# A change to a kernel

A Trainium2 kernel in raw Bass. Each change is traced through the code before it is run; then its result is given, and at the end why.

## The inputs

From the reference program:

~~~python
kernel_name = 'mk_adaln_d2_jaxref_r8_1da97c'
~~~

The reference program's inputs, by name, type and shape:

~~~text
L0_attn_x: float32 [8, 256, 128]
L0_attn_Wq: float32 [128, 128]
L0_attn_bq: float32 [128]
L0_attn_Wk: float32 [128, 128]
L0_attn_bk: float32 [128]
L0_attn_Wv: float32 [128, 128]
L0_attn_bv: float32 [128]
L0_attn_Wo: float32 [128, 128]
L0_attn_bo: float32 [128]
L0_ffn_router_w: float32 [16, 128]
L0_ffn_gate_up_proj: float32 [16, 128, 256]
L0_ffn_down_proj: float32 [16, 128, 128]
L0_ffn_shared_gate_w: float32 [512, 128]
L0_ffn_shared_up_w: float32 [512, 128]
L0_ffn_shared_down_w: float32 [128, 512]
L0_c: float32 [8, 128]
L0_wmod: float32 [128, 768]
L1_attn_W_Q: float32 [128, 128]
L1_attn_W_K: float32 [128, 128]
L1_attn_W_V: float32 [128, 128]
L1_attn_W_O: float32 [128, 128]
L1_ffn_w_gate: float32 [352, 128]
L1_ffn_w_up: float32 [352, 128]
L1_ffn_w_down: float32 [128, 352]
L1_c: float32 [8, 128]
L1_wmod: float32 [128, 768]
~~~

## The kernel

This version passes the check below. Parts that the changes do not touch are left out, as marked.

~~~python
from contextlib import ExitStack
import concourse.bass as bass
from concourse import mybir
ALU = mybir.AluOpType
ACT = mybir.ActivationFunctionType
AX_X = mybir.AxisListType.X
F32 = mybir.dt.float32
BF16 = mybir.dt.bfloat16
I32 = mybir.dt.int32
U32 = mybir.dt.uint32
ds = bass.ds
P = 128
NB, SEQ = 8, 256
TPB = SEQ // P
NT = NB * TPB
# ... lines 16 to 29 left out
E, F = 16, 128
SF = 512
# ... lines 32 to 37 left out
QB = 16
# ... lines 39 to 44 left out
def build(nc, x_in, ct_in, wmod_in, wattn0_in, bcol_in, brow_in, wattn1_in, router_in, wsh_in, wshd_in,
          wgu_in, wdn_in, ffn_up_in, ffn_down_in, out):
    with ExitStack() as ctx:
        def sb(name, shape, dt=F32):
            return ctx.enter_context(nc.sbuf_tensor(name, shape, dt))
        def sem(name):
            return ctx.enter_context(nc.semaphore(name))
# ... lines 52 to 63 left out
        ident = sb("ident", [P, P])
# ... lines 65 to 69 left out
        weights = sb("weights", [P, 16 + 2 * SF + SF + E * 3 * F])
        w_router = weights[:, 0:E]
        w_sh = weights[:, 16:16 + 2 * SF].rearrange("p (a f) -> p a f", a=2)
        w_shd = weights[:, 1040:1040 + SF].rearrange("p (f e) -> p f e", f=FT)
        w_gu = weights[:, 1552:1552 + 2 * E * F].rearrange("p (n f) -> p n f", n=E)
        w_dn = weights[:, 5648:5648 + E * F].rearrange("p (n e) -> p n e", n=E)
        zeros = sb("zeros", [P, 512])
        arena = sb("arena", [P, ARENA])
# ... lines 78 to 80 left out
            def take(self, n, dt=F32):
                words = n if dt in (F32, I32, U32) else (n + 1) // 2
                a = arena[:, self.at:self.at + words]
                self.at += words
                assert self.at <= ARENA, self.at
                return a if dt == F32 else a.bitcast(dt)
        ps = ctx.enter_context(nc.psum_tensor("ps", [P, 8, 512], F32))
        ps_nat = [ps[:, i, :] for i in (0, 1)]
        ps_t = [ps[:, 2:4, :].rearrange("p a n -> p (a n)"),
                ps[:, 4:6, :].rearrange("p a n -> p (a n)")]
        ps_pv, ps_m = ps[:, 6, :], ps[:, 7, :]
# ... lines 92 to 96 left out
        part = [[r.take(NPART * 512, BF16).rearrange("p (i t) -> p i t", i=NPART) for _ in range(2)]
                for _ in range(2)]
        full = [[r.take(512) for _ in range(2)] for _ in range(2)]
        rest = [[r.take(512) for _ in range(2)] for _ in range(2)]
        STACKS_AT = r.at
        stack_q = [r.take(H * SEQ, BF16).rearrange("p (h t) -> p h t", h=H) for _ in range(2)]
        stack_k = [r.take(H * SEQ, BF16).rearrange("p (h t) -> p h t", h=H) for _ in range(2)]
        STACKS_END = r.at
        v_nat = r.take(NT * P).rearrange("p (t e) -> p t e", t=NT)
        v_aug = [r.take(TPB * H * 32).rearrange("p (k h c) -> p k h c", k=TPB, h=H) for _ in range(2)]
        prob = [r.take(1024) for _ in range(2)]
        o_sb = [r.take(512) for _ in range(2)]
# ... lines 109 to 111 left out
        mx = [r.take(TPB * HH).rearrange("p (t h) -> p t h", t=TPB) for _ in range(2)]
        mx_hl = [r.take(TPB * 2 * HH, BF16).rearrange("p (t a h) -> p t a h", t=TPB, a=2) for _ in range(2)]
        mx_T = [r.take(TPB * P, BF16) for _ in range(2)]
# ... lines 115 to 125 left out
        q_max, q_scale, q_inv = (r.take(6 * P // QB) for _ in range(3))
# ... lines 127 to 129 left out
        shT = [r.take(512) for _ in range(FT)]
        sh_silu = [r.take(512) for _ in range(2)]
        et = lambda dt=F32: r.take(E * NT, dt).rearrange("p (e t) -> p e t", e=E)
        logit, is_top, tie, rank_in, total, upto, slot_of, picked = (et() for _ in range(8))
# ... lines 134 to 140 left out
        top, low, score, pos = (r.take(NT) for _ in range(4))
        part_tiles, tiles, end, start, start_slot = (r.take(E) for _ in range(5))
# ... lines 143 to 149 left out
        slot_in = [r.take(GT * P).rearrange("p (t e) -> p t e", t=GT) for _ in range(4)]
        slot_T, ex_silu, ex_act, ex_T = ([r.take(GT * P).rearrange("p (t e) -> p t e", t=GT) for _ in range(2)]
                                         for _ in range(4))
# ... lines 153 to 160 left out
        b_max, b_den = ([r.take(32) for _ in range(2)] for _ in range(2))
        qT = weights[:, 0:TOK]
        r.at = 0
        b_prob, b_pT = ([r.take(1024) for _ in range(2)] for _ in range(2))
        b_o, b_oT, b_y = ([r.take(TPB * P) for _ in range(2)] for _ in range(3))
        assert r.at <= STACKS_AT
        made = {}
        def sems(prefix, names="", **start):
            named = made.setdefault(prefix, {n: sem(f"{prefix}_{n}") for n in names.split()})
# ... lines 170 to 181 left out
        def act_mod_silu(act):
            act.wait_ge(s_in["ct"], 16)
            act.activation(sc[:], ct[:], ACT.Silu).then_inc(s_silu, 1)
# ... lines 185 to 190 left out
        def dve_mod_columns(dve, L):
# ... lines 192 to 198 left out
            dve.scalar_tensor_tensor(t1, g, -1.0, g, ALU.mult, ALU.max).then_inc(m["col_read"], 1)
            dve.tensor_scalar(t2, g, 0.0, 2.0, ALU.is_ge, ALU.mult).then_inc(m["col_read"], 1)
# ... lines 201 to 203 left out
            dve.scalar_tensor_tensor(g, t2, 1.0, t1, ALU.subtract, ALU.mult).then_inc(m["col_done"], 1)
        def pe_mod(pe, L):
# ... lines 206 to 208 left out
            for b in range(NB):
                if b >= 2:
                    pe.wait_ge(m["bc_read"], b - 1)
                for n, kind in enumerate((GA, SB, CB)):
                    mm = pe.matmul(ps_nat[b % 2][:, n * P:(n + 1) * P], modc[:, L, kind, b:b + 1].to_broadcast([P, P]),
                                   ident[:], start=True, stop=True)
                mm.then_inc(m["bc_mm"], 1)
        def pe_mod_kind(pe, L, kind, done):
            m = mod[L]
            for g in range(2):
                if done:
                    pe.wait_ge(m["bc_read"], done - 1 + g)
                for b in range(4):
                    mm = pe.matmul(ps_nat[g][:, b * P:(b + 1) * P],
                                   modc[:, L, kind, 4 * g + b:4 * g + b + 1].to_broadcast([P, P]), ident[:],
# ... lines 224 to 245 left out
        def dve_ln_fold(dve, s):
# ... lines 247 to 250 left out
            dve.tensor_tensor(diff, mean_e, mean_o, ALU.subtract).then_inc(s["fold"], 1)
            dve.tensor_tensor(varsum, var_e, var_o, ALU.add).then_inc(s["fold"], 1)
            dve.wait_ge(s["fold"], s["fold0"] + 3)
            dve.tensor_scalar(mean, mean2, 0.5, None, ALU.mult).then_inc(s["fold"], 1)
            dve.tensor_tensor(sq, diff, diff, ALU.mult).then_inc(s["fold"], 1)
            dve.wait_ge(s["fold"], s["fold0"] + 5)
            dve.tensor_scalar(quarter, sq, 0.25, EPS, ALU.mult, ALU.add).then_inc(s["fold"], 1)
            dve.wait_ge(s["fold"], s["fold0"] + 6)
            dve.scalar_tensor_tensor(var, varsum, 1.0 / P, quarter, ALU.mult, ALU.add).then_inc(s["fold"], 1)
# ... lines 260 to 263 left out
        def dve_ln_apply(dve, s):
            dve.wait_ge(s["root"], s["root0"] + 1)
            with dve.Fori(0, NB // 4) as i:
                for c in range(4):
                    b, p = 4 * i + c, c % 2
                    dve.wait_ge(s["xn_free"], s["xn_free0"] + b + 1)
                    for k in range(TPB):
                        t = TPB * b + k
                        dve.tensor_scalar(xn[:, p, k, :], x[:, ds(t, 1), :].rearrange("p a e -> p (a e)"),
                                          lnt[:, 1, ds(t, 1)], lnt[:, 7, ds(t, 1)],
                                          ALU.subtract, ALU.mult).then_inc(s["xn"], 1)
        def pe_ln_transpose(pe, s, L):
# ... lines 276 to 278 left out
            with pe.Fori(0, NB // 4) as i:
                for c in range(4):
# ... lines 281 to 283 left out
                    for k in range(TPB):
                        tr = pe.transpose(ps_nat[p][:, k * P:(k + 1) * P], xn[:, p, k, :], ident[:])
# ... lines 286 to 323 left out
        def dve_split(dve, s, i):
            for turn in range(2):
                n = 4 * i + 2 * turn
                for side in range(2):
                    dve.wait_ge(s["part0"], s["part00"] + n + side + 1)
                    dve.tensor_tensor(rest[side][turn], full[side][turn], part[side][turn][:, 0, :],
                                      ALU.subtract).then_inc(s["rest1"], 1)
                for side in range(2):
                    dve.wait_ge(s["rest1"], s["rest10"] + n + side + 1)
                    dve.wait_ge(s["part1"], s["part10"] + n + side + 1)
                    dve.tensor_tensor(part[side][turn][:, 2, :], rest[side][turn],
                                      part[side][turn][:, 1, :], ALU.subtract).then_inc(s["full_free"], 1)
# ... lines 336 to 477 left out
        def pe_o_T(pe, a, b, hf):
# ... lines 479 to 481 left out
            for qt in range(TPB):
                for jj in range(2):
                    mm = pe.transpose(ps_m[:, (2 * qt + jj) * P:(2 * qt + jj + 1) * P],
                                      o_sb[hf][:, jj * SEQ + qt * P:jj * SEQ + (qt + 1) * P], ident[:])
            mm.then_inc(s["misc_mm"], 1)
        def pe_on_T(pe, a, b):
            s = a.s
            pe.wait_ge(s["misc_read"], s["misc_read0"] + a.misc(b, "on"))
            for qt in range(TPB):
                mm = pe.transpose(ps_m[:, qt * P:(qt + 1) * P], o_nat[:, qt, :], ident[:])
# ... lines 492 to 542 left out
        def dve_max(dve, a, b, n):
# ... lines 544 to 553 left out
            dve.tensor_reduce(mx[hf][:, qt, w * g:w * (g + 1)], ps_nat[n % 2].rearrange("p (h k) -> p h k", h=w),
                              AX_X, ALU.max).then_inc(s["nat_read"], 1)
        def dve_max_cut(dve, a, b, hf):
# ... lines 557 to 562 left out
            dve.tensor_tensor(mx_hl[hf][:, :, 1, :], mx[hf], mx_hl[hf][:, :, 0, :], ALU.subtract)\
# ... lines 564 to 571 left out
        def dve_normalise(dve, a, b, hf):
# ... lines 573 to 583 left out
            dve.tensor_tensor(o_nat[:, :, hf * 64:hf * 64 + 64].rearrange("p t (g c) -> p t g c", c=DH),
                              m[:, :, :, 0:DH], dn.unsqueeze(3).to_broadcast([P, TPB, 8, DH]),
                              ALU.mult).then_inc(s["misc_read"], 1)
        def dve_gate(dve, a, b):
# ... lines 588 to 592 left out
            dve.tensor_tensor(y_att, ps_m[:, 0:TPB * P].rearrange("p (t e) -> p t e", t=TPB), g,
                              ALU.mult).then_inc(s["misc_read"], 1)
# ... lines 595 to 692 left out
        def pool_output_bias(pool):
# ... lines 694 to 696 left out
            pool.tensor_tensor(h[:, 0:NB, :], bc[:, :, 0, :], brow[:, 1, :].unsqueeze(1).to_broadcast([P, NB, P]),
                               op=ALU.mult).then_inc(s_bo, 1)
# ... lines 699 to 790 left out
        def sp_attention(sp, a):
            s = a.s
            sp_iteration(sp, a, 0, 0)
            if a.L == 0:
                sp.dma_start(w_gu, wgu_in).then_inc(moe["weights"], 16)
# ... lines 796 to 799 left out
            if a.L == 0:
                sp.dma_start(w_dn, wdn_in).then_inc(moe["weights"], 16)
# ... lines 802 to 808 left out
        moe = sems("moe", "zero zeroed weights consts h_ready hT_bank hT logit_mm router onehot count_mm "
                   "pos expert score scaled scattered up_mm up_read sh_silu sh_act down_mm sh_out "
                   "tA_mm slot_T gu_mm silu act tB_mm ex_T y_mm y added")
# ... lines 812 to 814 left out
        def dve_ln_half(dve, s, ready, i):
            nb = LN_UNROLL // TPB
            for j in range(LN_UNROLL):
                t = LN_UNROLL * i + j
                dve.tensor_scalar(h[:, ds(t, 1), :].rearrange("p a e -> p (a e)"),
                                  x[:, ds(t, 1), :].rearrange("p a e -> p (a e)"),
                                  lnt[:, 1, ds(t, 1)], lnt[:, 7, ds(t, 1)], ALU.subtract, ALU.mult).then_inc(s["xn"], 1)
# ... lines 822 to 824 left out
            dve.tensor_tensor(hb, hb, spread(2), ALU.mult).then_inc(s["xn"], 1)
            dve.wait_ge(s["xn"], s["xn0"] + (LN_UNROLL + 1) * i + LN_UNROLL + 1)
            dve.tensor_tensor(hb, hb, spread(1), ALU.add).then_inc(ready, 1)
        def pe_h_transpose(pe, part_):
            for t in range(LN_UNROLL * part_, LN_UNROLL * (part_ + 1)):
# ... lines 830 to 833 left out
                tr = pe.transpose(ps_nat[t // 4 % 2][:, t % 4 * P:(t % 4 + 1) * P], h[:, t, :], ident[:])
# ... lines 835 to 861 left out
        def dve_pick(dve):
# ... lines 863 to 866 left out
            dve.tensor_reduce(top, te(logit), AX_X, ALU.max).then_inc(m["router"], 1)
# ... lines 868 to 872 left out
            dve.tensor_tensor(tie, is_top, weight, ALU.mult).then_inc(m["router"], 1)
            dve.wait_ge(m["router"], 4)
            dve.tensor_reduce(low, te(tie), AX_X, ALU.max).then_inc(m["router"], 1)
# ... lines 876 to 887 left out
        def dve_scale(dve):
            m = moe
            dve.wait_ge(m["score"], 1)
            dve.tensor_tensor(h_scaled, h[:], score.unsqueeze(2).to_broadcast([P, NT, P]), ALU.mult).then_inc(m["scaled"], 1)
        def dve_slots(dve):
# ... lines 893 to 901 left out
            step(dve.tensor_tensor_scan(upto.rearrange("p e t -> p (e t)"), not_first.rearrange("p e t -> p (e t)"),
                                        total.rearrange("p e t -> p (e t)"), 0.0, ALU.mult, ALU.add))
            step(dve.tensor_scalar(part_tiles, upto[:, :, NT - 1], 1.0 / P, (P - 1.0) / P - 0.5 + 0.5 / P,
                                   ALU.mult, ALU.add))
            step(dve.tensor_scalar(tiles, part_tiles, MAGIC, MAGIC, ALU.add, ALU.subtract))
            step(dve.tensor_tensor_scan(end, ones_e, tiles, 0.0, ALU.mult, ALU.add))
            step(dve.tensor_tensor(start, end, tiles, ALU.subtract))
            step(dve.tensor_scalar(start_slot, start, float(P), None, ALU.mult))
            step(dve.tensor_tensor(rank_in, v(ps_nat[1][:, 0:256]), upto, ALU.add))
            step(dve.tensor_tensor(rank_in, rank_in, total, ALU.subtract))
            step(dve.tensor_tensor(slot_of, rank_in, start_slot.unsqueeze(2).to_broadcast([P, E, NT]), ALU.add))
            step(dve.tensor_tensor(picked, slot_of, onehot, ALU.mult))
            step(dve.tensor_reduce(pos, picked.rearrange("p e t -> p t e"), AX_X, ALU.add))
            dve.tensor_copy(pos_i, pos).then_inc(m["pos"], 1)
            step(dve.tensor_tensor(past, end.unsqueeze(1).to_broadcast([P, CAP, E]), tile_no, ALU.is_le))
            step(dve.tensor_reduce(expert_f, past, AX_X, ALU.add))
# ... lines 918 to 934 left out
        def dve_moe_add(dve):
# ... lines 936 to 939 left out
            dve.tensor_tensor(by_batch(shared), by_batch(shared), gb, ALU.mult).then_inc(m["added"], 1)
            dve.wait_ge(m["added"], 1)
            dve.tensor_tensor(x[:], x[:], shared, ALU.add).then_inc(m["added"], 1)
            for i in range(2):
# ... lines 944 to 946 left out
                dve.tensor_tensor(g, g, gb[:, i * NB // 2:(i + 1) * NB // 2], ALU.mult).then_inc(m["added"], 1)
# ... lines 948 to 950 left out
        def pe_shared(pe):
# ... lines 952 to 973 left out
            pe.wait_ge(m["weights"], 16 * 5)
# ... lines 975 to 982 left out
        def act_shared(act):
            m = moe
            def chunk(c):
                for f in range(FT):
                    act.wait_ge(m["up_mm"], 4 * c + f + 1)
                    act.activation(sh_silu[f % 2], ps_t[f % 2][:, 0:512], ACT.Silu).then_inc(m["sh_silu"], 1)
# ... lines 989 to 994 left out
        def dve_shared(dve):
            m = moe
            def chunk(c):
                for f in range(FT):
                    dve.wait_ge(m["sh_silu"], 4 * c + f + 1)
                    dve.wait_ge(m["down_mm"], 4 * c + 1)
                    dve.tensor_tensor(shT[f], sh_silu[f % 2], ps_t[f % 2][:, 512:1024], ALU.mult).then_inc(m["sh_act"], 1)
# ... lines 1002 to 1038 left out
        A_BANK = [ps[:, i, 0:GT * P].rearrange("p (t e) -> p t e", t=GT) for i in (0, 1)]
        G_BANK = [ps[:, i, :].rearrange("p (t f) -> p t f", t=GT) for i in (2, 3)]
        B_BANK = [ps[:, i, 0:GT * P].rearrange("p (t e) -> p t e", t=GT) for i in (4, 5)]
        Y_BANK = [ps[:, i, 0:GT * P].rearrange("p (t e) -> p t e", t=GT) for i in (6, 7)]
# ... lines 1043 to 1057 left out
        def pe_experts(pe):
            m = moe
            def weights_of(w, t):
                _, es = nc.values_load_multi_w_load_instructions(
# ... lines 1062 to 1064 left out
            def t_in(t):
# ... lines 1066 to 1069 left out
                for k in range(GT):
                    mm = pe.transpose(A_BANK[p][:, k, :], slot_in[t.buf(4)][:, k, :], ident[:])
# ... lines 1072 to 1081 left out
            def t_act(t):
# ... lines 1083 to 1086 left out
                for k in range(GT):
                    mm = pe.transpose(B_BANK[p][:, k, :], ex_act[p][:, k, :], ident[:])
# ... lines 1089 to 1102 left out
        def act_experts(act):
            m = moe
            def silu(t):
                act.wait_ge(m["gu_mm"], t.i + 1)
                act.activation(ex_silu[t.buf(2)], G_BANK[t.buf(2)][:, :, 0:F], ACT.Silu).then_inc(m["silu"], 1)
# ... lines 1108 to 1112 left out
            staged(act, [(1, silu), (2, act_T)], NGROUP, 2, 3)
        def dve_experts(dve):
# ... lines 1115 to 1120 left out
            def gated(t):
                p = t.buf(2)
                dve.wait_ge(m["silu"], t.i + 1)
                if t.reuses(2):
                    dve.wait_ge(m["tB_mm"], t.i - 1)
                dve.tensor_tensor(ex_act[p], ex_silu[p], G_BANK[p][:, :, F:2 * F], ALU.mult).then_inc(m["act"], 1)
# ... lines 1127 to 1138 left out
        def dve_block_sums(dve):
            dve.wait_ge(ln[2]["bank_free"], ln[2]["bank_free0"] + NB + 2)
            dve.tensor_reduce(sums, hT[:].rearrange("p (n k) -> p n k", k=BLK), AX_X, ALU.add).then_inc(sel["sum"], 1)
# ... lines 1142 to 1176 left out
        B_SC = [ps[:, i, 0:TPB * P] for i in range(4)]
        B_ALL = ps[:, 0:4, 0:TPB * P].rearrange("p r (t h k) -> p r (t h) k", t=TPB, h=4)
        B_T = ps[:, 4:6, :].rearrange("p a n -> p (a n)")
        B_KV, B_MISC = ps[:, 6, :], ps[:, 7, :]
# ... lines 1181 to 1203 left out
        def pe_blocks(pe):
            m = blk
            def queries(c):
                pe.matmul(ps[:, c, :], wqk_hd[:, 0, :], hT[:, c * 512:(c + 1) * 512], start=True, stop=True)\
# ... lines 1208 to 1237 left out
            def prob_T(b):
# ... lines 1239 to 1241 left out
                for u in range(8):
                    mm = pe.transpose(B_T[:, u * P:(u + 1) * P], b_prob[b % 2][:, u * P:(u + 1) * P], ident[:])
# ... lines 1244 to 1258 left out
            def out_T(b):
                pe.wait_ge(m["o"], 2 * b + 2)
                for t in range(TPB):
                    mm = pe.transpose(B_MISC[:, t * P:(t + 1) * P], b_o[b % 2][:, t * P:(t + 1) * P], ident[:])
# ... lines 1263 to 1296 left out
        def act_blocks(act):
            m = blk
            def queries(c):
                act.wait_ge(m["q_mm"], c + 1)
                act.activation(qT[:, c * 512:(c + 1) * 512], ps[:, c, :], ACT.Copy).then_inc(m["q_sb"], 1)
# ... lines 1302 to 1332 left out
        def dve_blocks(dve):
            m = blk
            def values(t):
                dve.wait_ge(m["v_mm"], t + 1)
                dst = vexp[:, t * BPT:(t + 1) * BPT, :].rearrange("p n (h c) -> p n h c", c=DH + 1)[:, :, :, 0:DH]
                dve.tensor_tensor(dst, B_KV.rearrange("p (n h d) -> p n h d", n=BPT, d=DH),
                                  vmask.rearrange("p (h d) -> p h d", d=DH).unsqueeze(1).to_broadcast([P, BPT, H, DH]),
                                  ALU.mult).then_inc(m["v_exp"], 1)
            def softmax(b):
                p = b % 2
                dve.wait_ge(m["s_mm"], m["s_mm0"] + b + 1)
                mx_ = b_max[p].rearrange("p (r g) -> p r g", r=4)
                dve.tensor_reduce(mx_, B_ALL, AX_X, ALU.max).then_inc(m["max"], 1)
                dve.wait_ge(m["max"], b + 1)
                if b >= 2:
                    dve.wait_ge(m["t_mm"], b - 1)
                dve.tensor_tensor(b_prob[p].rearrange("p (r g k) -> p r g k", r=4, k=BLK), B_ALL,
                                  mx_.unsqueeze(3).to_broadcast([P, 4, TPB * 4, BLK]), ALU.subtract).then_inc(m["sub"], 1)
            def normalise(b):
                p = b % 2
                dve.wait_ge(m["pv"], b + 1)
                o = B_MISC[:, 0:TPB * VW].rearrange("p (t h c) -> p t h c", t=TPB, c=DH + 1)
                dn = b_den[p].rearrange("p (t h) -> p t h", t=TPB)
                dve.reciprocal(dn, o[:, :, :, DH]).then_inc(m["o"], 1)
                dve.wait_ge(m["o"], 2 * b + 1)
                if b >= 2:
                    dve.wait_ge(m["oT_mm"], b - 1)
                dve.tensor_tensor(b_o[p].rearrange("p (t h d) -> p t h d", t=TPB, d=DH), o[:, :, :, 0:DH],
                                  dn.unsqueeze(3).to_broadcast([P, TPB, H, DH]), ALU.mult).then_inc(m["o"], 1)
            def gate(b):
                dve.wait_ge(m["wo_mm"], m["wo_mm0"] + b + 1)
                if b >= 2:
                    dve.wait_ge(m["added"], b - 1)
                dve.tensor_tensor(b_y[b % 2].rearrange("p (t e) -> p t e", t=TPB),
                                  B_MISC[:, 0:TPB * P].rearrange("p (t e) -> p t e", t=TPB),
                                  bc[:, b:b + 1, 0, :].to_broadcast([P, TPB, P]), ALU.mult).then_inc(m["gated"], 1)
            def next_stats(b):
                dve.wait_ge(m["added"], b + 1)
                for k in range(TPB):
                    dve_ln_tile_stats(dve, ln[3], TPB * b + k)
            dve.wait_ge(m["consts"], 6)
            dve.tensor_reduce(kmask, head_of.rearrange("p (h r) -> p h r", r=4), AX_X, ALU.max).then_inc(m["kmask"], 1)
            dve.wait_ge(m["consts"], 8)
            values(0)
            values(1)
            for s in range(NB + 4):
                if s < NB:
                    softmax(s)
                if s + 1 < NB:
                    values(2 * s + 2)
                    values(2 * s + 3)
                if 0 <= s - 3 < NB:
                    gate(s - 3)
                if 0 <= s - 2 < NB:
                    normalise(s - 2)
                if 0 <= s - 4 < NB:
                    next_stats(s - 4)
        def pool_blocks(pool):
            m = blk
            for b in range(NB):
                pool.wait_ge(m["gated"], b + 1)
                xs = x[:, b * TPB:(b + 1) * TPB, :]
                pool.tensor_tensor(xs, xs, b_y[b % 2].rearrange("p (t e) -> p t e", t=TPB), op=ALU.add)\
                    .then_inc(m["added"], 1)
        ffn = sems("ffn", "loaded w_step wq wT_mm wT diag wd_mm wdT ready xhat xT_mm hT h_mm max inv h_norm h_sq h_magic "
                   "h_sum h_rounded hq a_norm a_sq a_magic a_sum a_rounded aq")
        for name, shared_with in (("gu_mm", "gu_mm"), ("silu", "silu"), ("act", "act"), ("qT_mm", "tA_mm"), ("qT", "slot_T"),
                                  ("aT_mm", "tB_mm"), ("aT", "ex_T"), ("down", "y_mm"), ("added", "y")):
            ffn.update({name: moe[shared_with], name + "0": NGROUP})
        s_out = sem("out_stored")
        NPAIR = NT // 2
        PP, PW = 2 * P, 2 * W1
        wuT = wmod[:, 0, :, :].rearrange("p k e -> p (k e)")[:, 0:PW]
        wdT = weights[:, 2048:2048 + NB * 3 * P].rearrange("p (b f e) -> p b f e", b=NB, f=3)
        r = Region()
        wd_diag = [weights[:, 5120 + i * P:5120 + (i + 1) * P] for i in range(2)]
        nmr = r.take(NT)
        f_base = r.take(1)
        f_x, f_hT, h_sq, hq, xT = ([r.take(PP) for _ in range(2)] for _ in range(5))
        h_magic = [r.take(PP, BF16) for _ in range(2)]
# ... lines 1413 to 1419 stand in the diff
        Q_STEPS = 8
        SHRINK = 1.0 - 2.0 ** -21
        GROW = 2.0 ** 22 - 4.0
        FLOOR = 1.5 * 2.0 ** 22
        CURVE = (2.0 ** 23 / 12.0) ** 0.5
        BASE = 2.0 ** 24 / 3.0
        def blocks_of(a):
            return a.rearrange("p (n k) -> p n k", k=QB)
        def widen(a):
            return a.unsqueeze(2).to_broadcast([P, a.shape[-1], QB])
        def fp4(eng, src, norm, magic, mx_, scale, inv, step, n0):
            eng.tensor_reduce(mx_, blocks_of(src), AX_X, ALU.max, apply_absolute_value=True).then_inc(step, 1)
            eng.wait_ge(step, n0 + 1)
            eng.tensor_scalar(scale, mx_, 1.0 / 6.0, 1e-12, ALU.mult, ALU.max).then_inc(step, 1)
            eng.wait_ge(step, n0 + 2)
            eng.reciprocal(inv, scale).then_inc(step, 1)
            eng.wait_ge(step, n0 + 3)
            eng.scalar_tensor_tensor(blocks_of(norm), blocks_of(src), SHRINK, widen(inv), ALU.mult, ALU.mult).then_inc(step, 1)
            eng.wait_ge(step, n0 + 4)
            eng.scalar_tensor_tensor(magic, norm, -1.0, norm, ALU.mult, ALU.max).then_inc(step, 1)
            eng.wait_ge(step, n0 + 5)
            eng.tensor_scalar(magic, magic, GROW, FLOOR, ALU.mult, ALU.max).then_inc(step, 1)
            eng.wait_ge(step, n0 + 6)
            eng.tensor_tensor(norm, norm, magic, ALU.add).then_inc(step, 1)
            eng.wait_ge(step, n0 + 7)
            eng.tensor_tensor(norm, norm, magic, ALU.subtract).then_inc(step, 1)
            eng.wait_ge(step, n0 + 8)
            return eng.tensor_tensor(blocks_of(src), blocks_of(norm), widen(scale), ALU.mult)
        def sp_ffn_weights(sp):
            sp.wait_ge(att[0].s["misc_read"], att[0].misc(NB - 1, "wo") + 1)
            sp.dma_start(wu_nat[:, 0:5, :], ffn_up_in[0:5 * P, :].rearrange("(t p) k -> p t k", p=P)).then_inc(ffn["loaded"], 16)
            sp.dma_start(wu_nat[:, 5, :], ffn_up_in[2 * W1 - P:2 * W1, :]).then_inc(ffn["loaded"], 16)
            sp.dma_start(wd_nat, ffn_down_in).then_inc(ffn["loaded"], 16)
        def dve_ffn_weights(dve):
            f = ffn
            dve.wait_ge(f["loaded"], 48)
            fp4(dve, wu_nat.rearrange("p t k -> p (t k)"), q_norm, q_magic, q_max, q_scale, q_inv, f["w_step"], 0)\
                .then_inc(f["wq"], 1)
            dve.wait_ge(f["wq"], 1)
            fp4(dve, wd_nat, q_norm[:, 0:W1], q_magic[:, 0:W1], q_max[:, 0:W1B], q_scale[:, 0:W1B], q_inv[:, 0:W1B],
                f["w_step"], Q_STEPS).then_inc(f["wq"], 1)
        def pe_ffn_weights(pe):
            f = ffn
            pe.wait_ge(f["wq"], 2)
            for t in range(6):
                mm = pe.transpose(ps_t[0][:, t * P:(t + 1) * P], wu_nat[:, t, :], ident[:])
            mm.then_inc(f["wT_mm"], 1)
            for b in range(NB):
                pe.wait_ge(f["diag"], b + 1)
                if b >= 2:
                    pe.wait_ge(f["wdT"], 2 * b - 2)
                for t in range(3):
                    w = min(P, W1 - t * P)
                    mm = pe.matmul(ps_t[1][0:w, (b % 2) * 512 + t * P:(b % 2) * 512 + (t + 1) * P],
                                   wd_nat[:, t * P:t * P + w], wd_diag[b % 2], start=True, stop=True)
                mm.then_inc(f["wd_mm"], 1)
        def act_ffn_weights(act):
            f = ffn
            def diagonal(b):
                if b >= 2:
                    act.wait_ge(f["wd_mm"], b - 1)
                act.activation(wd_diag[b % 2], ident[:], ACT.Copy, scale=modc[:, 1, GB, b:b + 1]).then_inc(f["diag"], 1)
            act.wait_ge(f["wT_mm"], 1)
            act.activation(wuT[:, 0:512], ps_t[0][:, 0:512], ACT.Copy).then_inc(f["wT"], 1)
            act.activation(wuT[:, 512:576], ps_t[0][:, 512:576], ACT.Copy).then_inc(f["wT"], 1)
            act.activation(wuT[:, 576:704], ps_t[0][:, 5 * P:6 * P], ACT.Copy).then_inc(f["wT"], 1)
            act.wait_ge(mod[1]["col_done"], 2)
            diagonal(0)
            diagonal(1)
            for b in range(NB):
                at = (b % 2) * 512
                act.wait_ge(f["wd_mm"], b + 1)
                act.activation(wdT[:, b, 0:2, :], ps_t[1][:, at:at + 2 * P].rearrange("p (f e) -> p f e", f=2), ACT.Copy)\
                   .then_inc(f["wdT"], 1)
                act.activation(wdT[0:W1 - 2 * P, b, 2, :], ps_t[1][0:W1 - 2 * P, at + 2 * P:at + 3 * P], ACT.Copy)\
                   .then_inc(f["wdT"], 1)
# ... lines 1496 to 1502 stand in the diff
        def pairs(a):
            return a.rearrange("p (t n) -> p t n", t=2)
        def pe_ffn(pe):
            f = ffn
            def x_T(t):
                pe.wait_ge(f["xhat"], 2 * t + 2)
                if t:
                    pe.wait_ge(f["hT"], t)
                if t >= 3:
                    pe.wait_ge(f["qT"], f["qT0"] + t - 2)
                for n in range(2):
                    mm = pe.transpose(F_XT[:, n * P:(n + 1) * P], f_x[t % 2][:, n * P:(n + 1) * P], ident[:])
                mm.then_inc(f["xT_mm"], 1)
            def h_back(t):
                pe.wait_ge(f["hT"], t + 1)
                if t:
                    pe.wait_ge(f["h_norm"], t)
                for n in range(2):
                    mm = pe.transpose(F_H[:, n * P:(n + 1) * P], f_hT[t % 2][:, n * P:(n + 1) * P], ident[:])
                mm.then_inc(f["h_mm"], 1)
            def q_T(t):
                pe.wait_ge(f["hq"], t + 1)
                pe.wait_ge(f["hT"], min(t + 3, NPAIR))
                if t:
                    pe.wait_ge(f["qT"], f["qT0"] + t)
                for n in range(2):
                    mm = pe.transpose(F_QT[:, n * P:(n + 1) * P], hq[t % 2][:, n * P:(n + 1) * P], ident[:])
                mm.then_inc(f["qT_mm"], 1)
            def gate_up(t):
                pe.wait_ge(f["qT"], f["qT0"] + t + 1)
                if t:
                    pe.wait_ge(f["act"], f["act0"] + t)
                for n in range(2):
                    for a in range(2):
                        mm = pe.matmul(FGU[:, n, a, 0:W1], xT[t % 2][:, n * P:(n + 1) * P], wuT[:, a * W1:(a + 1) * W1],
                                       start=True, stop=True)
                mm.then_inc(f["gu_mm"], 1)
            def a_T(t):
                pe.wait_ge(f["aq"], t + 1)
                if t:
                    pe.wait_ge(f["added"], f["added0"] + t)
                for n in range(2):
                    for c in range(3):
                        w = min(P, W1 - c * P)
                        mm = pe.transpose(FB[0:w, n, c * P:(c + 1) * P],
                                          f_q[t % 2][:, n * W1 + c * P:n * W1 + c * P + w], ident[:])
                mm.then_inc(f["aT_mm"], 1)
            def down(t):
                pe.wait_ge(f["aT"], f["aT0"] + 2 * t + 2)
                for n in range(2):
                    for c in range(3):
                        w = min(P, W1 - c * P)
                        mm = pe.matmul(F_Y[:, n, :], aT[t % 2][0:w, n, c, :], wdT[0:w, t, c, :],
                                       start=c == 0, stop=c == 2)
                mm.then_inc(f["down"], 1)
            pe.wait_ge(f["wT"], 3)
            pe.wait_ge(f["wdT"], 2 * NB)
            x_T(0)
            h_back(0)
            for s in range(NPAIR + 4):
                if s + 1 < NPAIR:
                    x_T(s + 1)
                if 0 <= s - 1 < NPAIR:
                    q_T(s - 1)
                    gate_up(s - 1)
                if s + 1 < NPAIR:
                    h_back(s + 1)
                if 0 <= s - 3 < NPAIR:
                    a_T(s - 3)
                    down(s - 3)
        def act_ffn(act):
            f = ffn
            def normal(t):
                for n in range(2):
                    if t >= 2 and n == 0:
                        act.wait_ge(f["xT_mm"], t - 1)
                    act.activation(f_x[t % 2][:, n * P:(n + 1) * P], x[:, 2 * t + n, :], ACT.Identity,
                                   bias=nmr[:, 2 * t + n:2 * t + n + 1], scale=lnt[:, 7, 2 * t + n:2 * t + n + 1])\
                       .then_inc(f["xhat"], 1)
            def modulate(t):
                act.wait_ge(f["xT_mm"], t + 1)
                if t >= 2:
                    act.wait_ge(f["h_mm"], t - 1)
                act.activation(f_hT[t % 2], F_XT, ACT.Identity, bias=modc[:, 1, SB, t:t + 1], scale=modc[:, 1, CB, t:t + 1])\
                   .then_inc(f["hT"], 1)
            def h_magic_(t):
                act.wait_ge(f["h_norm"], t + 1)
                if t >= 2:
                    act.wait_ge(f["hq"], t - 1)
                act.activation(h_sq[t % 2], h_norm[t % 3], ACT.Square, scale=CURVE).then_inc(f["h_sq"], 1)
                act.wait_ge(f["h_sq"], t + 1)
                act.activation(h_magic[t % 2], h_sq[t % 2], ACT.Identity, bias=f_base).then_inc(f["h_magic"], 1)
            def q_T(t):
                act.wait_ge(f["qT_mm"], f["qT_mm0"] + t + 1)
                if t >= 2:
                    act.wait_ge(f["gu_mm"], f["gu_mm0"] + t - 1)
                act.activation(xT[t % 2], F_QT, ACT.Copy).then_inc(f["qT"], 1)
            def silu(t):
                act.wait_ge(f["gu_mm"], f["gu_mm0"] + t + 1)
                if t >= 2:
                    act.wait_ge(f["act"], f["act0"] + t - 1)
                act.activation(pairs(f_silu[t % 2]), FGU[:, :, 0, 0:W1], ACT.Silu).then_inc(f["silu"], 1)
            def a_magic(t):
                act.wait_ge(f["a_norm"], t + 1)
                if t >= 2:
                    act.wait_ge(f["aq"], t - 1)
                act.activation(f_sq[t % 2], f_norm[t % 2], ACT.Square, scale=CURVE).then_inc(f["a_sq"], 1)
                act.wait_ge(f["a_sq"], t + 1)
                act.activation(f_magic[t % 2], f_sq[t % 2], ACT.Identity, bias=f_base).then_inc(f["a_magic"], 1)
            def a_T(t):
                act.wait_ge(f["aT_mm"], f["aT_mm0"] + t + 1)
                if t >= 2:
                    act.wait_ge(f["down"], f["down0"] + t - 1)
                act.activation(aT[t % 2][:, :, 0:2, :], FB[:, :, 0:2 * P].rearrange("p t (f n) -> p t f n", f=2),
# ... lines 1617 to 1622 stand in the diff
            modulate(0)
            for s in range(NPAIR + 4):
                if s + 1 < NPAIR:
                    modulate(s + 1)
                if s + 2 < NPAIR:
                    normal(s + 2)
                if 0 <= s - 1 < NPAIR:
# ... lines 1630 to 1639 stand in the diff
        def dve_ffn(dve):
            f = ffn
            def add(t):
# ... lines 1643 to 1648 stand in the diff
                h, a, q = s, s - 2, s % 4
                with_h, with_a = h < NPAIR, 0 <= a < NPAIR
                n = (1 if with_h else 0) + (1 if with_a else 0)
                if n:
                    cols = slice(0 if with_a else PW // QB, NBK if with_h else PW // QB)
                    if with_h:
# ... lines 1655 to 1661 stand in the diff
                        if a >= 2:
# ... lines 1663 to 1676 stand in the diff
                    dve.wait_ge(f["inv"], 2 * s + 2)
                    if with_h:
                        dve.scalar_tensor_tensor(blocks_of(h_norm[h % 3]), blocks_of(F_H), SHRINK, widen(f_inv[q][:, HB]),
                                                 ALU.mult, ALU.mult).then_inc(f["h_norm"], 1)
                    if with_a:
                        if a >= 2:
                            dve.wait_ge(f["a_sum"], a - 1)
                        dve.scalar_tensor_tensor(blocks_of(f_norm[a % 2]), blocks_of(f_act[a % 2]), SHRINK,
                                                 widen(f_inv[q][:, AB]), ALU.mult, ALU.mult).then_inc(f["a_norm"], 1)
                if 0 <= s - 4 < NPAIR:
                    add(s - 4)
                if with_h:
                    dve.wait_ge(f["h_magic"], h + 1)
                    if h >= 3:
# ... lines 1691 to 1702 stand in the diff
                pool.wait_ge(f["h_sum"], t + 1)
                pool.tensor_tensor(h_sum[t % 3], h_magic[t % 2], h_sum[t % 3], op=ALU.subtract)\
                    .then_inc(f["h_rounded"], 1)
                pool.wait_ge(f["h_rounded"], t + 1)
                if t >= 2:
                    pool.wait_ge(f["qT_mm"], f["qT_mm0"] + t - 1)
                pool.tensor_tensor(blocks_of(hq[t % 2]), blocks_of(h_sum[t % 3]), widen(f_scale[t % 4][:, HB]), op=ALU.mult)\
                    .then_inc(f["hq"], 1)
            def a_out(t):
                pool.wait_ge(f["a_sum"], t + 1)
                pool.tensor_tensor(f_sum[t % 2], f_magic[t % 2], f_sum[t % 2], op=ALU.subtract)\
                    .then_inc(f["a_rounded"], 1)
                pool.wait_ge(f["a_rounded"], t + 1)
                if t >= 2:
                    pool.wait_ge(f["aT_mm"], f["aT_mm0"] + t - 1)
# ... lines 1718 to 1728 stand in the diff
                sp.dma_start(out[ds(t * PP, PP), :].rearrange("(t p) e -> p t e", p=P), x[:, ds(2 * t, 2), :]).then_inc(s_out, 16)
            sp.wait_ge(s_out, 16 * NPAIR)
        block = ctx.enter_context(nc.Block())
        @block.sync
        def _(sp):
            sp.dma_start(ct[:], ct_in).then_inc(s_in["ct"], 16)
            sp.dma_start(wmod[:, 0], wmod_in[:, 0]).then_inc(s_in["wmod"], 16)
            sp.dma_start(x[:], x_in.rearrange("(t p) e -> p t e", p=P)).then_inc(s_in["x"], 16)
            sp.dma_start(wattn[0][:], wattn0_in).then_inc(s_in["attn"], 16)
            sp.dma_start(bcol[:], bcol_in).then_inc(s_in["bias"], 16)
            sp.dma_start(brow[:], brow_in.unsqueeze(0).to_broadcast([P, 2, P])).then_inc(s_in["bias"], 16)
            for dst, src in ((w_router, router_in), (w_sh, wsh_in), (w_shd, wshd_in)):
                sp.dma_start(dst, src).then_inc(moe["weights"], 16)
            sp_constants(sp, att[0])
            sp_store_parts(sp, att[0])
            sp_attention(sp, att[0])
            sp_ffn_weights(sp)
            sp.dma_start(wattn[1][:], wattn1_in).then_inc(s_in["attn"], 16)
            sp_experts(sp)
            sp_out(sp)
        @block.gpsimd
        def _(pool):
            pool.memset(half[:], -0.5).then_inc(s_half, 1)
            pool.memset(zeros[:], 0.0).then_inc(moe["zero"], 1)
            pool.memset(ident[:], 0.0).then_inc(s_id, 1)
            pool.memset(identb[:], 0.0).then_inc(s_id, 1)
            pool.wait_ge(s_id, 2)
            for m in (ident, identb):
                pool.affine_select(out=m[:], in_=m[:], compare_op=ALU.not_equal, fill=1.0, base=0,
                                   pattern=[[-1, P]], channel_multiplier=1).then_inc(s_id, 1)
            pool_ln_root(pool, ln[0])
            pool_constants(pool, att[0])
            pool_attention(pool, att[0])
            pool_ln_root(pool, ln[1])
            pool.wait_ge(att[0].s["misc_read"], att[0].misc(NB - 1, "wo") + 1)
            pool_moe_constants(pool)
            pool_scatter(pool)
            pool_gather(pool)
            pool_blocks_constants(pool)
            pool_ln_root(pool, ln[2])
            pool_blocks(pool)
            pool_ln_root(pool, ln[3])
            pool_ffn(pool)
        @block.scalar
        def _(act):
            act_mod_silu(act)
            act_mod(act, 0)
            act_mod_kind(act, 0, 3, NB)
            act_ln_modulate(act, ln[0], 0)
            act.wait_ge(s_in["bias"], 32)
            for i in range(2):
                act_split(act, att[0].s, 0, i)
            act_attention(act, att[0])
            act_shared(act)
            act_experts(act)
            act_mod_kind(act, 1, 0, 0)
            act_ffn_weights(act)
            act_ln_modulate(act, ln[2], 1)
            act_blocks(act)
            act_ffn(act)
        @block.vector
        def _(dve):
            dve_mod_columns(dve, 0)
            dve.wait_ge(s_in["x"], 16)
            dve_ln_stats(dve, ln[0])
            dve_ln_apply(dve, ln[0])
            dve_split(dve, att[0].s, 0)
            dve.wait_ge(s_in["bias"], 32)
            dve_v_out(dve, att[0].s, 0)
            dve_split(dve, att[0].s, 1)
            dve_attention(dve, att[0])
            dve_ln_fold(dve, ln[1])
            dve.wait_ge(ln[1]["root"], ln[1]["root0"] + 1)
            with dve.Fori(0, LN_HALVES) as i:
                dve_ln_half(dve, ln[1], moe["h_ready"], i)
            dve_shared(dve)
            dve_experts(dve)
            dve_mod_columns(dve, 1)
            dve_ffn_weights(dve)
            dve_moe_add(dve)
# ... lines 1809 to 1816 left out
        def _(pe):
# ... lines 1818 to 1874 left out
~~~

## The check

Each version is built for the chip and then run in the instruction-level simulator with its race detector on. The run must end, and the outputs must be finite and agree with the reference within bounds. A version can fail by a data race, a semaphore race, a deadlock, NaN or inf, wrong values, a read of memory that it has not written, or a refusal by the build. The simulator fills memory that was never written with NaN and refuses most reads of bytes that still belong to an earlier tile.

## Change 1, to the kernel above

~~~diff
--- before.py
+++ after.py
@@ -1413,7 +1413,8 @@
         f_magic = [r.take(PW, BF16) for _ in range(2)]
         h_norm, h_sum = ([r.take(PP) for _ in range(3)] for _ in range(2))
         NBK = (PW + PP) // QB
-        f_max, f_scale, f_inv = ([r.take(NBK) for _ in range(4)] for _ in range(3))
+        f_scale, f_inv = ([r.take(NBK) for _ in range(4)] for _ in range(2))
+        silu_warm = r.take(2)
         f_silu, f_act, f_sq, f_q = ([r.take(PW) for _ in range(2)] for _ in range(4))
         f_norm, f_sum = ([r.take(PW) for _ in range(2)] for _ in range(2))
         aT = [r.take(6 * P).rearrange("p (t f n) -> p t f n", t=2, f=3) for _ in range(2)]
@@ -1496,7 +1497,7 @@
                 if b + 2 < NB:
                     diagonal(b + 2)
         F_XT, F_QT = ps[:, 0, 0:PP], ps[:, 0, PP:2 * PP]
-        F_H = ps[:, 1, 0:PP]
+        F_H, f_max = ps[:, 1, 0:PP], ps[:, 1, PP:PP + NBK]
         FGU = ps[:, 2:6, :].rearrange("p (t a) n -> p t a n", t=2)
         FB = ps[:, 6:8, :]
         F_Y = FB[:, :, 3 * P:4 * P]
@@ -1617,6 +1618,7 @@
                                ACT.Copy).then_inc(f["aT"], 1)
                 rest_ = W1 - 2 * P
                 act.activation(aT[t % 2][0:rest_, :, 2, :], FB[0:rest_, :, 2 * P:3 * P], ACT.Copy).then_inc(f["aT"], 1)
+            act.activation(silu_warm[:, 0:1], ident[:, 0:1], ACT.Silu)
             act.wait_ge(f["ready"], 2)
             normal(0)
             normal(1)
@@ -1630,10 +1632,10 @@
                     q_T(s - 1)
                 if s < NPAIR:
                     h_magic_(s)
+                if 0 <= s - 1 < NPAIR:
+                    silu(s - 1)
                 if 0 <= s - 2 < NPAIR:
                     a_magic(s - 2)
-                if 0 <= s - 1 < NPAIR:
-                    silu(s - 1)
                 if 0 <= s - 3 < NPAIR:
                     a_T(s - 3)
         AB, HB = slice(0, PW // QB), slice(PW // QB, NBK)
@@ -1643,6 +1645,11 @@
                 dve.wait_ge(f["down"], f["down0"] + t + 1)
                 xt = x[:, 2 * t:2 * t + 2, :]
                 dve.tensor_tensor(xt, F_Y, xt, ALU.add).then_inc(f["added"], 1)
+            def a_sum(a):
+                dve.wait_ge(f["a_magic"], a + 1)
+                if a >= 2:
+                    dve.wait_ge(f["aq"], a - 1)
+                dve.tensor_tensor(f_sum[a % 2], f_magic[a % 2], f_norm[a % 2], ALU.subtract).then_inc(f["a_sum"], 1)
             dve.wait_ge(ln[3]["root"], ln[3]["root0"] + 1)
             dve.scalar_tensor_tensor(nmr, lnt[:, 1, :], -1.0, lnt[:, 7, :], ALU.mult, ALU.mult).then_inc(f["ready"], 1)
             for s in range(NPAIR + 4):
@@ -1655,7 +1662,7 @@
                         dve.wait_ge(f["h_mm"], h + 1)
                         if s >= 4:
                             dve.wait_ge(f["hq"], s - 3)
-                        dve.tensor_reduce(f_max[q][:, HB], blocks_of(F_H), AX_X, ALU.max, apply_absolute_value=True)\
+                        dve.tensor_reduce(f_max[:, HB], blocks_of(F_H), AX_X, ALU.max, apply_absolute_value=True)\
                            .then_inc(f["max"], 1)
                     if with_a:
                         dve.wait_ge(f["silu"], f["silu0"] + a + 1)
@@ -1663,14 +1670,17 @@
                             dve.wait_ge(f["a_norm"], a - 1)
                         dve.tensor_tensor(pairs(f_act[a % 2]), pairs(f_silu[a % 2]), FGU[:, :, 1, 0:W1], ALU.mult)\
                            .then_inc(f["act"], 1)
+                    if 0 <= s - 3 < NPAIR:
+                        a_sum(s - 3)
+                    if with_a:
                         dve.wait_ge(f["act"], f["act0"] + a + 1)
                         if s >= 6:
                             dve.wait_ge(f["aq"], a - 3)
-                        dve.tensor_reduce(f_max[q][:, AB], blocks_of(f_act[a % 2]), AX_X, ALU.max,
+                        dve.tensor_reduce(f_max[:, AB], blocks_of(f_act[a % 2]), AX_X, ALU.max,
                                           apply_absolute_value=True).then_inc(f["max"], 1)
                     done = min(s + 1, NPAIR) + max(0, min(s - 1, NPAIR))
                     dve.wait_ge(f["max"], done)
-                    dve.tensor_scalar(f_scale[q][:, cols], f_max[q][:, cols], 1.0 / 6.0, 1e-12, ALU.mult, ALU.max)\
+                    dve.tensor_scalar(f_scale[q][:, cols], f_max[:, cols], 1.0 / 6.0, 1e-12, ALU.mult, ALU.max)\
                        .then_inc(f["inv"], 1)
                     dve.wait_ge(f["inv"], 2 * s + 1)
                     dve.reciprocal(f_inv[q][:, cols], f_scale[q][:, cols]).then_inc(f["inv"], 1)
@@ -1691,12 +1701,8 @@
                         dve.wait_ge(f["hq"], h - 2)
                     dve.tensor_tensor(h_sum[h % 3], h_magic[h % 2], h_norm[h % 3], ALU.subtract)\
                        .then_inc(f["h_sum"], 1)
-                if with_a:
-                    dve.wait_ge(f["a_magic"], a + 1)
-                    if a >= 2:
-                        dve.wait_ge(f["aq"], a - 1)
-                    dve.tensor_tensor(f_sum[a % 2], f_magic[a % 2], f_norm[a % 2], ALU.subtract)\
-                       .then_inc(f["a_sum"], 1)
+                if not n and 0 <= s - 3 < NPAIR:
+                    a_sum(s - 3)
         def pool_ffn(pool):
             f = ffn
             def h_out(t):
@@ -1718,11 +1724,11 @@
                 pool.tensor_tensor(blocks_of(f_q[t % 2]), blocks_of(f_sum[t % 2]), widen(f_scale[(t + 2) % 4][:, AB]), op=ALU.mult)\
                     .then_inc(f["aq"], 1)
             pool.memset(f_base, BASE).then_inc(f["ready"], 1)
-            for s in range(NPAIR + 2):
+            for s in range(NPAIR + 3):
+                if s >= 3:
+                    a_out(s - 3)
                 if s < NPAIR:
                     h_out(s)
-                if s >= 2:
-                    a_out(s - 2)
         def sp_out(sp):
             with sp.Fori(0, NPAIR) as t:
                 sp.wait_ge(ffn["added"], ffn["added0"] + t + 1)
~~~

### Trace

1. Hunks, in order.
- Hunk 1: `f_max` leaves the arena (4 × NBK words) and `silu_warm = r.take(2)` follows `f_scale, f_inv`. Every later name moves down 238 words.
- Hunk 2: `f_max` becomes `ps[:, 1, PP:PP + NBK]`, one copy in PSUM bank 1 beside `F_H`.
- Hunk 3: ACT gains a Silu into `silu_warm[:, 0:1]` before `act.wait_ge(f["ready"], 2)`, with no increment.
- Hunk 4: `silu(s - 1)` moves ahead of `a_magic(s - 2)`.
- Hunks 5, 7 and 9: DVE `a_sum(s - 3)` replaces the sum of `a = s - 2` at the end of the step.
- Hunks 6 and 8: the maxima are written to and read from PSUM `f_max`.
- Hunk 10: Pool runs `a_out(s - 3)` before `h_out(s)`, over NPAIR + 3 steps.

2. Sizes. `wuT` is filled to column 704, so PW = 704 and W1 = 352. PP = 256, NBK = 960/16 = 60, AB = 0:44, HB = 44:60, NPAIR = 8. `f_max` takes fp32 columns 256 to 315 of bank 1, inside the 512 columns. The DVE writes are fp32 and `tensor_scalar` has one PSUM tensor input, so both operands are legal.

3. Could DVE touch bank 1 while PE transposes into `F_H`? At s = 0, DVE waits `h_mm` ≥ 1, then writes HB, reads `f_max`, waits `inv` ≥ 2 and issues `h_norm(0)`. PE `h_back(1)` waits `h_norm` ≥ 1. At s = 4, the HB write, AB write and scale read all lie between `h_mm` ≥ 5 and `h_norm(4)`, and `h_back(5)` needs `h_norm` ≥ 5. At s = 8 and 9 only AB is used and no `h_back` remains. The line `pe.wait_ge(f["h_norm"], t)` keeps the two engines apart.

4. Is one copy of `f_max` enough? Step s reads it in the scale instruction, and `dve.wait_ge(f["inv"], 2 * s + 1)` follows before the next step writes. `dve.wait_ge(f["max"], done)` orders writes before reads: done = 1 at s = 0, 2 + 1 + 1 = 4 at s = 2, 16 at s = 9. Columns 44:60 alone are read at s = 0 and 1, all 60 from s = 2, and 0:44 at s = 8 and 9. Every column read was written in that step. The transposes address only columns 0:256, and clearing written-bits does not clear data, as the Trainium skill's PSUM page states.

5. Trip counts of `a_sum`. n is nonzero for s ≤ 9, so s = 3..9 run `a_sum(0..6)`; s = 10 has n = 0 and runs `a_sum(7)`; s = 11 gives t = 8 and is skipped. Pool runs `a_out(0..7)` at s = 3..10. Both make eight.

6. Buffers under the later sum. `a_norm(a)` reuses `f_norm[a % 2]` and waits `a_sum` ≥ a − 1; by then `a_sum(a - 1)` has been issued. That sum waited for `a_magic`, so ACT's read of `f_norm` is over. `f_sum` reuse waits `aq` ≥ a − 1. `f_magic` reuse waits `aq` ≥ t − 1 on ACT. `f_scale[q]` AB, written at step s, was last read by `a_out(s - 6)`; the wait `aq` ≥ a − 3 = s − 5 covers it. `f_silu` keeps its `act` wait.

7. Does the new order deadlock? At step s, ACT `silu(s - 1)` needs `gate_up(s - 1)`, which needs ACT `q_T(s - 1)` (earlier in the step) and DVE `act(s - 2)`. That needs `silu(s - 2)` from ACT step s − 1 and `h_back(s)` from PE step s − 1. DVE `a_sum(s - 3)` needs `a_magic(s - 3)`, issued at ACT step s − 1, and `aq` ≥ s − 4, from Pool step s − 2.
- Pool `a_out(s - 3)` before `h_out(s)` needs only that sum, which precedes `h_sum(s)` on DVE.
- DVE `add(s - 4)` needs `down(s - 4)` at PE step s − 1, fed by `a_out(s - 4)` at Pool step s − 1.
- At the tail, DVE s = 10 runs `add(6)` and then `a_sum(7)`; PE `a_T(7)` needs `added` ≥ 7 and `aq` ≥ 8, which arrive in that order.
No cycle appears.

8. Where is `silu_warm`? `Region`'s constructor is left out; `r = Region()` passes no start, and 0 is the natural start, as the reset `r.at = 0` suggests. Words: `nmr` 16 and `f_base` 1 give 17; five pairs of 256 give 2577; `h_magic` 2 × 128 gives 2833; `f_magic` 2 × 352 gives 3537; `h_norm, h_sum` 6 × 256 gives 5073; `f_scale, f_inv` 8 × 60 gives 5553. So `silu_warm` is words 5553 and 5554.

9. What did the block-attention phase hold there? After `r.at = 0`: `b_prob, b_pT` 4 × 1024 reach 4096; `b_o` reaches 4608, `b_oT` 5120; `b_y[0]` is 5120:5376 and `b_y[1]` is 5376:5632. Word 5553 is column 177 of `b_y[1]`.

10. Is the last use of `b_y[1]` ordered with the ACT write? For b = 7, DVE `gate(7)` writes `b_y[1]` after `wo_mm`, and Pool reads it after `gated` ≥ 8, incrementing `added`. The other FFN writes sit behind that: DVE fills `nmr` after the `ln[3]` root, and ACT's `normal` waits `ready` ≥ 2. The new Silu stands before that wait. ACT has only its own `act_blocks` queue ahead of it. Part of that function is left out, but its work feeds PE, whose output product comes before `gate(7)`; no printed line makes ACT wait for `gated` or `added`. In the other direction, the Silu increments nothing that DVE or Pool could wait on before touching `b_y[1]`.

11. Could ACT's queue order help? The architecture page of the Trainium skill says engines run in parallel and synchronize only through semaphores. ACT's in-order queue says nothing about DVE and Pool. In time, the Silu may land before `gate(7)` overwrites the word, leaving values right, or amid `gate(5)`/`gate(7)` and Pool's reads. Either way the pair stays unordered.

12. Remaining checks. `ident` was written long before, so the Silu's input is initialized; `silu_warm` is never read. The moved `f_silu`, `f_act`, `aT` and the rest are first written after work gated by `ready` or the root. The arena use shrinks.

13. Weighing. The PSUM move, the delayed sum and the Pool order close. The fault is the ungated ACT write to word 5553 against DVE's write and Pool's read of `b_y[1]`, independent of timing for a race detector. The remaining doubt is the unseen `Region` start and the unseen end of `act_blocks`. The forecast is a data race at the hand-over from block attention to the FFN.

Verdict before the run: it fails with a data race (chance of passing: 14 in 100).

### Result

The version failed with a data race.

~~~text
RaceCondition: Single-core race (core 0)
WRITE(arena) without proper synchronization with prior op READ(arena) which is Pool instruction #98, but this WRITE is only synchronized with Pool instructions through #97.
Prior Instruction I-742 :  PL TensorTensor wait:S[blk_gated]>=6 out=[dt.float32@x_set+1280:[[2048, 128], [1, 256]]] in=[dt.float32@x_set+1280:[[2048, 128], [1, 256]], dt.float32@arena_set+5376:[[25600, 128], [1, 256]]] op=AluOpType.add  update:S[blk_added]++1
Current Instruction I-1561 : ACT Activation out=[dt.float32@arena_set+5553:[[25600, 128], [1, 1]]] in=[dt.float32@ident_set:[[128, 128], [1, 1]], 0, 1, 0] func=ActivationFunctionType.Silu 
~~~

## Trying a fix

Steps 8 to 10 already found it. ACT I-1561 writes arena word 5553, column 177 of `b_y[1]` (5376:5632); prior I-742 is Pool #98, the `blk_gated` >= 6 add (b = 5). ACT is ordered only through Pool #97. A repair can use scratch that is already free before `ready`.

~~~diff
--- before.py
+++ after.py
@@ -1415,5 +1415,5 @@
         NBK = (PW + PP) // QB
         f_scale, f_inv = ([r.take(NBK) for _ in range(4)] for _ in range(2))
-        silu_warm = r.take(2)
+        silu_warm = wd_diag[0]
         f_silu, f_act, f_sq, f_q = ([r.take(PW) for _ in range(2)] for _ in range(4))
         f_norm, f_sum = ([r.take(PW) for _ in range(2)] for _ in range(2))
~~~

ACT itself fills `wd_diag[0]`, and `act_ffn_weights` ends behind `wd_mm` >= 8, after PE's last read, so the early Silu stays before the `ready` wait and is ordered. Its columns of `weights` lie clear of `qT` and `wdT`. Later arena names move down two words, with first writes behind `ready` or the root. Risks are a left-out user of those columns and a fault in the PSUM maxima or later sum that this race hid; both look small. Chance of passing: 88 in 100.

The patched version passed the check.

The pass confirms that scratch in `wd_diag[0]` removes the race, and neither risk that was weighed came true: the check met no clash with a left-out user of those columns and no second fault behind the race. The patched version was not run on a chip. It cures the fault: the early Silu stays ahead of the `ready` wait, no wait is added and no part of the change is given up. The PSUM maxima and the later sum passed only together, so neither is proven alone. No other printed place needs mending.

## Why change 1 failed

The deciding rule, from the Trainium skill's architecture page, is that engines synchronize only through semaphores. Before the change, word 5553 was the first word of `f_inv[0]`, which DVE alone writes, after the `ln[3]` root. ACT's first write of the phase stood behind `act.wait_ge(f["ready"], 2)`, whose increments follow Pool's last add. A chip is exposed too: a Silu landing before Pool's read for b = 5, or between `gate(7)` and Pool's last read, would put a wrong column into `x`.

The trace in hindsight. The forecast was right, by the real cause. Steps 8 to 10 decided it, and the message settles the doubt about `Region`'s start. Steps 8 and 10 leaned on left-out lines.

Step 1 is false in "Hunks 5, 7 and 9", "Hunks 6 and 8" and "Hunk 10": the diff has nine hunks. The seventh holds the new `a_sum` call, the AB maximum and the scale read; the eighth removes the old sum; the ninth is Pool.

Step 7's "needs only that sum" is false: for t >= 2, `a_out(t)` also waits `aT_mm` >= t - 1. That is `a_T(s - 5)` at PE step s - 2, so no cycle follows.

Step 11's "before `gate(7)` overwrites the word, leaving values right" is false as a general claim: it holds only if Pool's read for b = 5 is also over. The write of `gate(5)` itself is likely ordered before the Silu: DVE's `gate(6)` comes after it and waits `added` >= 5, which fits a view of Pool that ends one add short of b = 5. The accesses left open are then `gate(7)`'s write and Pool's reads for b = 5 and 7.

To carry over. When a warm-up or dummy instruction is put ahead of a phase's first wait, compute the address of its scratch output and find which earlier phase still uses those words on other engines. A result that nobody reads is still a write.
